# A change to a kernel

A Trainium2 kernel in raw Bass. Each change is traced through the code before it is run; then its result is given, and at the end why.

## The inputs

From the reference program:

~~~python
kernel_name = 'mk_decoder_postln_d1_seqx_r8_c48b53'
~~~

The reference program's inputs, by name, type and shape:

~~~text
x: float32 [64, 64, 256]
ctx_2048: float32 [64, 64, 256]
itok_BxS_0_1023: int32 [64, 64]
L0_attn_Wq: float32 [256, 2048]
L0_attn_Wk: float32 [256, 2048]
L0_attn_Wv: float32 [256, 2048]
L0_attn_Wproj: float32 [2048, 256]
L0_attn_q_rms_w: float32 [128]
L0_attn_k_rms_w: float32 [128]
L0_attn_subln_w: float32 [128]
L0_xattn_W_kvc: float32 [256, 64]
L0_xattn_W_dq: float32 [256, 96]
L0_xattn_W_uq: float32 [96, 2048]
L0_xattn_W_qr: float32 [96, 1024]
L0_xattn_W_uk: float32 [64, 2048]
L0_xattn_W_kr: float32 [64, 64]
L0_xattn_W_uv: float32 [64, 2048]
L0_xattn_W_o: float32 [2048, 256]
L0_ffn_w_gate: float32 [1024, 256]
L0_ffn_w_up: float32 [1024, 256]
L0_ffn_w_down: float32 [256, 1024]
~~~

## The kernel

This version passes the check below. Parts that the changes do not touch are left out, as marked.

~~~python
import concourse.bass as bass
from concourse import mybir
from concourse.alu_op_type import AluOpType as ALU
from contextlib import ExitStack
F32 = mybir.dt.float32
BF16 = mybir.dt.bfloat16
I32 = mybir.dt.int32
ACT = mybir.ActivationFunctionType
AX = mybir.AxisListType.X
P = 128
B, T, C = 64, 64, 256
TOK = B * T
H, D = 16, 128
CC = C // P
TILE = 512
NT = TOK // TILE
PB = TILE // P
HT = TILE // 2
NB = TOK // P
BT = TILE // T
KVC, QC, R = 64, 96, 64
HP = H // 2
DFF = 1024
FC = DFF // P
EPS = 1e-5
SCALE = (D + R) ** -0.5
NEG = -1e30
EXP_LN = "natural_log_exp_and_others"
LOOKBACK = 8
WCOLS = 3 * CC * D + C
MAGIC = 12582912.0
PASSES = ((0, 0), (0, 1), (1, 0))
def wait(eng, sem, count):
    if not isinstance(count, int) or count > 0:
        eng.wait_ge(sem, count)
def high(tile, rows, lo, hi):
    return tile[rows, lo:hi].bitcast(BF16)[:, 1::2]
def high_of(tile, i):
    return tile[:, i, :].bitcast(BF16)[:, 1::2]
def slots(eng, slot, heads, inner=NT, lags=4, peel_last=False):
    last = heads * inner
    for j in range(inner):
        slot(0, j, j, lambda lag: lag <= j)
    looped = heads - 1 if peel_last else heads
    if looped > 1:
        with eng.Fori(1, looped) as h:
            for j in range(inner):
                slot(h, j, h * inner + j, lambda lag: True)
    for n in range(looped * inner, last):
        slot(heads - 1, n - looped * inner, n, lambda lag: True)
    for j in range(lags - 1):
        slot(heads, j, last + j, lambda lag: lag > j)
def at(tile, i):
    return tile[:, i] if isinstance(i, int) else tile[:, bass.ds(i, 1)].squeeze(1)
def build(nc, a, out):
    ctx = ExitStack()
    with ctx:
        def sem(name):
            return ctx.enter_context(nc.semaphore(name))
        def sb(name, shape, dt, where=ctx):
            return where.enter_context(nc.sbuf_tensor(name, shape, dt))
        X = sb("X", [P, NB, C], F32)
        ident = sb("ident", [P, P], F32)
        eps_col = sb("eps_col", [P, 1], F32)
        late = cross_weights(a, sem, sb)
        norm1, norm2 = (Norm(nc, X, eps_col, sem, sb, tag) for tag in ("ln1", "ln2"))
        with ExitStack() as part:
            self_attention(nc, a, X, norm1, ident, eps_col, late, sem, lambda n, s, d: sb(n, s, d, part), part)
        with ExitStack() as part:
            cross_attention(nc, a, X, norm1, norm2, ident, late, sem, lambda n, s, d: sb(n, s, d, part), part)
        with ExitStack() as part:
            feed_forward(nc, a, X, norm2, eps_col, ident, late, out, sem, lambda n, s, d: sb(n, s, d, part), part)
def self_attention(nc, a, X, norm, ident, eps_col, late, sem, sb, part):
    xT = sb("xT", [P, 2, CC, TOK], BF16)
    W = sb("W", [P, 2, 2, WCOLS], BF16)
    x_stage = late["x_stage"]
    w_stage = sb("w_stage", [P, WCOLS], F32)
    bias = sb("bias", [P, H, T], F32)
    qkw = sb("qkw", [P, 4], F32)
    ones = sb("ones", [P, T], BF16)
    eps_qy = sb("eps_qy", [P, 2, 2 * PB], F32)
    q_sq, k_sq, y_sq = sb("q_sq", [P, TILE], F32), sb("k_sq", [P, TILE], F32), sb("y_sq", [P, TILE], F32)
    q_sql, k_sql, y_sql = sb("q_sql", [P, TILE], BF16), sb("k_sql", [P, TILE], BF16), sb("y_sql", [P, TILE], BF16)
    q, ql = sb("q", [P, 2, TILE], F32), sb("ql", [P, 2, TILE], BF16)
    kh, kl = sb("k_hi", [P, 2, TILE], BF16), sb("k_lo", [P, 2, TILE], BF16)
    rk = sb("rk", [P, 2, HT], F32)
    y, yl = sb("y", [P, TILE], F32), sb("yl", [P, TILE], BF16)
    v, vl = sb("v", [P, 4, TILE], F32), sb("vl", [P, 4, TILE], BF16)
    scores, probs = sb("scores", [P, PB, T], F32), sb("probs", [P, PB, T], F32)
    pth, ptl = sb("pth", [P, HT], BF16), sb("ptl", [P, HT], BF16)
    ntop, total = sb("ntop", [P, PB], F32), sb("total", [P, PB], F32)
# ... lines 92 to 100 stand in the diff
    s_q, s_k, s_v, s_s, s_pt, s_y, s_proj = (sem("a_" + n) for n in ("q", "k", "v", "s", "pt", "y", "proj"))
    s_qss, s_kss, s_yss = sem("a_qss"), sem("a_kss"), sem("a_yss")
    s_qsq, s_ksq, s_ysq = sem("a_qsq"), sem("a_ksq"), sem("a_ysq")
    s_qsql, s_ksql, s_ysql = sem("a_qsql"), sem("a_ksql"), sem("a_ysql")
    s_kln, s_rk, s_srk, s_mean, s_rln, s_r = (sem("a_" + n) for n in ("kln", "rk", "srk", "mean", "rln", "r"))
    s_qe, s_ke, s_ve, s_ye, s_pte = (sem("a_" + n) for n in ("qe", "ke", "ve", "ye", "pte"))
# ... lines 107 to 112 stand in the diff
    STEPS = HL * NT
    def weight(parity, z, i, c):
        return W[:, parity, z, (i * CC + c) * D:(i * CC + c + 1) * D]
    def next_head(g, j):
        last = isinstance(g, int) and HL * g + j // NT + 1 == H
        return HL * g + j // NT + 1 if j % NT in W_AT and not last else None
    with nc.Block() as block:
        @block.sync
        def _(sp):
            xsrc = a["xT"].rearrange("(c p) t -> p c t", p=P)
            def load_x(i):
                sp.dma_start(x_stage[:, i % 2], xsrc[:, :, i * TILE:(i + 1) * TILE]).then_inc(s_xld[i % 2], 16)
# ... lines 125 to 130 stand in the diff
                sp.dma_start(qkw[:, k:k + 1], a["L0_attn_" + n].rearrange("(p o) -> p o", o=1)).then_inc(s_const, 16)
            sp.dma_start(ident[:, :], a["ident"]).then_inc(s_const, 16)
            load_x(1)
            sp.dma_start(bias[:, :, :], a["bias"].rearrange("p (h n) -> p h n", h=H)).then_inc(s_biasld, 16)
            sp.wait_ge(s_wlo, 2)
# ... lines 136 to 145 stand in the diff
            for i in range(2):
                sp.wait_ge(s_xlo, NT - 1 + i)
                sp.dma_start(x_stage[:, i % 2], csrc[:, :, i * TILE:(i + 1) * TILE]).then_inc(late["s_ctx"][i % 2], 16)
            with sp.Fori(2, H) as h:
                sp.wait_ge(s_wlo, 2 * h)
                load_w(h)
        @block.tensor
        def _(pe):
            def project(dst, i, parity, tok):
                last = None
                for c in range(CC):
                    for k, (u, z) in enumerate(PASSES):
                        last = nc.tensor.matmul(dst[:, :], weight(parity, u, i, c), xT[:, z, c, tok],
                                                start=(c == 0 and k == 0), stop=(c == CC - 1 and k == 2))
                return last
            def row_square_sums(col, sq, low):
# ... lines 162 to 168 stand in the diff
                tok = slice(t * TILE, (t + 1) * TILE)
                if has(0):
# ... lines 171 to 183 stand in the diff
                                last = nc.tensor.matmul(svP[:, b * D:(b + 1) * D],
                                                        xT[:, u, c, t * TILE + b * P:t * TILE + (b + 1) * P], weight(parity, z, 2, c),
                                                        start=(c == 0 and i == 0), stop=(c == CC - 1 and i == 2))
                    last.then_inc(s_v, 1)
# ... lines 188 to 193 stand in the diff
                    wait(pe, s_ye, n - 2)
                    for m in range(PB // 2):
                        last = nc.tensor.transpose(pyP[:, m * P:(m + 1) * P], probs[:, 2 * m:2 * m + 2, :].rearrange("q i k -> q (i k)"), ident[:, :])
                    last.then_inc(s_pt, 1)
                if has(3):
                    wait(pe, s_yl, n - 2)
                    wait(pe, s_acc, n - 3)
                    for b in range(PB):
                        for i, (u, z) in enumerate(PASSES):
                            y_part = high(y, slice(None), b * P, (b + 1) * P) if u == 0 else yl[:, b * P:(b + 1) * P]
                            last = nc.tensor.matmul(projP[:, b * C:(b + 1) * C], y_part, W[:, (j - 3) // NT % 2, z, 3 * CC * D:],
                                                    start=(i == 0), stop=(i == 2))
                    last.then_inc(s_proj, 1)
# ... lines 207 to 219 stand in the diff
                    s = (j - 1) % 2
                    wait(pe, s_ql, n)
                    wait(pe, s_kl, n)
                    wait(pe, s_ve, n + 1 if has(0) else n)
                    wait(pe, s_bias, n - 1)
                    q_parts, k_parts = (high_of(q, s), ql[:, s, :]), (kh[:, s, :], kl[:, s, :])
                    for i in range(PB):
                        for k, (u, z) in enumerate(PASSES):
                            for p in range(2):
                                own = slice(p * HT + i * T, p * HT + (i + 1) * T)
                                last = nc.tensor.matmul(svP[p * T:(p + 1) * T, i * T:(i + 1) * T], q_parts[u][:, own], k_parts[z][:, own],
                                                        start=(k == 0), stop=(k == 2))
                    last.then_inc(s_s, 1)
                if has(2):
                    s = (j - 2) % 4
                    wait(pe, s_ptl, n - 1)
                    wait(pe, s_vl, n - 1)
                    p_parts = (pth, ptl)
                    for m in range(PB // 2):
                        for p in range(2):
                            d = slice((2 * p + m) * D, (2 * p + m + 1) * D)
                            col = slice(m * P + p * T, m * P + (p + 1) * T)
                            for k, (u, z) in enumerate(PASSES):
                                for half in range(2):
                                    rows = slice(half * T, (half + 1) * T)
                                    v_part = high(v[:, s, :], rows, d.start, d.stop) if u == 0 else vl[rows, s, d]
                                    last = nc.tensor.matmul(pyP[:, half * TILE + col.start:half * TILE + col.stop], v_part, p_parts[z][rows, col],
                                                            start=(k == 0), stop=(k == 2))
                    last.then_inc(s_y, 1)
            pe.wait_ge(s_init, 1)
            pe.wait_ge(s_const, 4 * 16)
            slots(pe, slot, H // HL, STEPS, peel_last=True)
        @block.scalar
        def _(act):
            def high_x(i):
                act.wait_ge(s_xld[i % 2], 16 * (i // 2 + 1))
                nc.scalar.activation(xT[:, 0, :, i * TILE:(i + 1) * TILE], x_stage[:, i % 2], ACT.Copy).then_inc(s_xhi, 1)
            def high_w(h, parity, part_):
                cols = slice(part_ * WP, (part_ + 1) * WP)
                if part_ == 0:
                    wait(act, s_wsc, h + 1)
                nc.scalar.activation(W[:, parity, 0, cols], w_stage[:, cols], ACT.Copy).then_inc(s_whi, 1)
            def slot(g, j, n, has):
                if has(3):
                    wait(act, s_y, n - 2)
                    wait(act, s_yss, n - 3)
                    by_pair = pyP[:, :].rearrange("d (e x) -> d e x", e=2)[:, :, 0:HT].rearrange("d e (m n) -> d m e n", m=PB // 2)
                    nc.scalar.activation(y_sq[:, :].rearrange("d (m e n) -> d m e n", m=PB // 2, e=2), by_pair, ACT.Square).then_inc(s_ysq, 1)
                    wait(act, s_proj, n - 3)
                    nc.scalar.activation(y[:, :].rearrange("d (m e n) -> d m e n", m=PB // 2, e=2), by_pair, ACT.Copy).then_inc(s_ye, 1)
# ... lines 270 to 276 stand in the diff
                if has(2):
                    wait(act, s_top, n - 1)
                    wait(act, s_pt, n - 2)
                    wait(act, s_eps, n - 2)
                    for b in range(PB):
                        last = nc.scalar.activation(probs[:, b, :], scores[:, b, :], ACT.Exp, bias=ntop[:, b:b + 1], accum_out=total[:, b:b + 1])
                    last.then_inc(s_exp, 1)
                if has(0):
                    wait(act, s_k, n + 1)
# ... lines 286 to 292 stand in the diff
                    wait(act, s_bias, n - 1 if has(2) else n - 2)
                    wait(act, s_acc, n - 3)
                    nc.scalar.activation(r[:, cols], mean_sq[:, cols], ACT.Ln).then_inc(s_rln, 1)
                    wait(act, s_rln, n)
                    nc.scalar.activation(r[:, cols], r[:, cols], ACT.Exp, scale=-0.5).then_inc(s_r, 1)
                if has(2):
                    wait(act, s_pt, n - 1)
                    wait(act, s_y, n - 2)
                    nc.scalar.activation(pth[:, :], pyP[:, 0:HT], ACT.Copy).then_inc(s_pte, 1)
                if has(0):
                    wait(act, s_s, n - 1)
# ... lines 304 to 310 stand in the diff
                    if h is not None:
                        wait(act, s_proj, NT * (h - 1))
                        high_w(h, (j // NT + 1) % 2, W_AT.index(j % NT))
            nc.scalar.preload_act_table_set(EXP_LN)
            act.wait_ge(s_init, 1)
            high_x(0)
            high_w(0, 0, 0)
            high_w(0, 0, 1)
            act.wait_ge(s_qkw, 1)
            slots(act, slot, H // HL, STEPS, peel_last=True)
        @block.vector
        def _(dve):
            def low_x(i):
                dve.wait_ge(s_xhi, i + 1)
                nc.vector.tensor_tensor(xT[:, 1, :, i * TILE:(i + 1) * TILE], x_stage[:, i % 2], xT[:, 0, :, i * TILE:(i + 1) * TILE],
                                        ALU.subtract).then_inc(s_xlo, 1)
            def scale_w(h):
                wait(dve, s_wld, 16 * (h + 1))
                wp = w_stage[:, 3 * CC * D:]
                nc.vector.tensor_scalar(wp, wp, qkw[:, 2:3], None, ALU.mult).then_inc(s_wsc, 1)
            def mask_of(i):
                m = late["mask"][:, i * BT:(i + 1) * BT, :]
                dve.wait_ge(late["s_square"], 2 * i + 2)
                nc.vector.tensor_scalar(m, m, (LOOKBACK / 2) ** 2, NEG, ALU.is_gt, ALU.mult)
            def slot(g, j, n, has):
                if has(2):
                    row = at(bias, HL * g + (j - 2) // NT)
                    if isinstance(n, int) and n == 2:
                        dve.wait_ge(s_biasld, 16)
                    wait(dve, s_s, n - 1)
                    wait(dve, s_rk, n - 1)
                    nc.vector.tensor_tensor(svP[:, 0:HT], svP[:, 0:HT], rk[:, j % 2, :], ALU.mult).then_inc(s_srk, 1)
                    wait(dve, s_srk, n - 1)
                    wait(dve, s_r, n - 1)
                    wait(dve, s_exp, n - 2)
                    for b in range(PB):
                        last = nc.vector.scalar_tensor_tensor(scores[:, b, :], svP[:, b * T:(b + 1) * T], r[:, b:b + 1], row, ALU.mult, ALU.add)
                    last.then_inc(s_bias, 1)
                    wait(dve, s_bias, n - 1)
# ... lines 350 to 357 stand in the diff
                    for b in range(PB):
                        acc = X[:, jj * PB + b, :]
                        last = nc.vector.scalar_tensor_tensor(acc, projP[:, b * C:(b + 1) * C], r[:, PB + b:PB + b + 1], acc, ALU.mult, ALU.add)
                    last.then_inc(s_acc, 1)
                    if isinstance(n, int) and n - 4 >= (H - 1) * NT:
                        wait(dve, s_acc, n - 3)
                        for b in range(PB):
                            norm.statistics(jj * PB + b)
                if has(2):
                    wait(dve, s_exp, n - 1)
                    wait(dve, s_mean, n - 1)
                    nc.vector.scalar_tensor_tensor(eps_qy[:, j % 2, PB:2 * PB], total[:, :], EPS, total[:, :], ALU.mult, ALU.mult).then_inc(s_eps, 1)
                if has(0):
                    wait(dve, s_v, n + 1)
                    wait(dve, s_y, n - 3)
                    nc.vector.tensor_copy(v[:, j % 4, :], svP[:, :]).then_inc(s_ve, 1)
                if has(1) or has(3):
                    cols = slice(0 if has(1) else PB, 2 * PB if has(3) else PB)
                    if has(1):
                        wait(dve, s_qss, n)
                    if has(3):
# ... lines 379 to 385 stand in the diff
                        low_x(j + 1)
                if has(2):
                    wait(dve, s_pte, n - 1)
                    wait(dve, s_y, n - 2)
                    nc.vector.tensor_tensor(ptl[:, :], pyP[:, 0:HT], pth[:, :], ALU.subtract).then_inc(s_ptl, 1)
                if has(0):
                    s = j % 2
                    wait(dve, s_ke, n + 1)
                    wait(dve, s_s, n - 1)
                    nc.vector.scalar_tensor_tensor(kl[:, s, :], kP[:, :], qkw[:, 3:4], kh[:, s, :], ALU.mult, ALU.subtract).then_inc(s_kl, 1)
                    h = next_head(g, j)
                    if h is not None and j % NT == W_AT[0]:
                        scale_w(h)
                if has(0) and isinstance(n, int) and n == j:
                    if j == MASK_AT - 1:
                        dve.wait_ge(late["s_seg"], 3 * 16)
                        nc.vector.tensor_copy(late["segf"][:, :], late["seg"][:, :]).then_inc(late["s_segf"], 1)
                    if MASK_AT < j <= MASK_AT + NT:
                        mask_of(j - MASK_AT - 1)
            nc.vector.memset(ones[:, :], 1.0)
            nc.vector.memset(eps_qy[:, :, :], EPS)
            nc.vector.memset(eps_col[:, :], EPS).then_inc(s_init, 1)
            low_x(0)
            dve.wait_ge(s_const, 4 * 16)
            nc.vector.scalar_tensor_tensor(qkw[:, 3:4], qkw[:, 0:1], D ** -0.5, qkw[:, 1:2],
                                           ALU.mult, ALU.mult).then_inc(s_qkw, 1)
            scale_w(0)
            dve.wait_ge(s_qkw, 1)
            slots(dve, slot, H // HL, STEPS, lags=5, peel_last=True)
        @block.gpsimd
        def _(pool):
            def low_part(dst, src):
                return nc.gpsimd.tensor_tensor(dst[:, :], src[:, :], high(src, slice(None), 0, TILE), ALU.subtract)
            def low_w(h, parity, part_):
                cols = slice(part_ * WP, (part_ + 1) * WP)
                wait(pool, s_whi, 2 * h + part_ + 1)
                nc.gpsimd.tensor_tensor(W[:, parity, 1, cols], w_stage[:, cols], W[:, parity, 0, cols], ALU.subtract).then_inc(s_wlo, 1)
            def square_of_tile(i):
                segf, keys, s_square = late["segf"], late["keys"], late["s_square"]
                m = late["mask"][:, i * BT:(i + 1) * BT, :]
                pool.wait_ge(late["s_segf"], 1)
                nc.gpsimd.tensor_tensor(m, segf[:, i * BT:(i + 1) * BT].unsqueeze(2).to_broadcast([P, BT, T]),
                                        keys[:, :].unsqueeze(1).to_broadcast([P, BT, T]), ALU.subtract).then_inc(s_square, 1)
                pool.wait_ge(s_square, 2 * i + 1)
                nc.gpsimd.tensor_tensor(m, m, m, ALU.mult).then_inc(s_square, 1)
            def slot(g, j, n, has):
                if has(3):
                    wait(pool, s_ysq, n - 2)
                    wait(pool, s_yss, n - 3)
                    low_part(y_sql, y_sq).then_inc(s_ysql, 1)
                    wait(pool, s_ye, n - 2)
                    wait(pool, s_proj, n - 3)
                    low_part(yl, y).then_inc(s_yl, 1)
                if has(0):
                    wait(pool, s_qsq, n + 1)
                    wait(pool, s_qss, n)
                    low_part(q_sql, q_sq).then_inc(s_qsql, 1)
                    wait(pool, s_ksq, n + 1)
                    wait(pool, s_kss, n)
                    low_part(k_sql, k_sq).then_inc(s_ksql, 1)
                    wait(pool, s_qe, n + 1)
                    wait(pool, s_s, n - 1)
                    nc.gpsimd.tensor_tensor(ql[:, j % 2, :], q[:, j % 2, :], high_of(q, j % 2), ALU.subtract).then_inc(s_ql, 1)
                    wait(pool, s_ve, n + 1)
                    wait(pool, s_y, n - 3)
                    nc.gpsimd.tensor_tensor(vl[:, j % 4, :], v[:, j % 4, :], high_of(v, j % 4), ALU.subtract).then_inc(s_vl, 1)
                    h = next_head(g, j)
                    if h is not None:
                        low_w(h, (j // NT + 1) % 2, W_AT.index(j % NT))
                    if isinstance(n, int) and n == j and MASK_AT <= j < MASK_AT + NT:
                        square_of_tile(j - MASK_AT)
            low_w(0, 0, 0)
            low_w(0, 0, 1)
            slots(pool, slot, H // HL, STEPS, peel_last=True)
class Norm:
    def __init__(self, nc, X, eps_col, sem, sb, tag):
        self.nc, self.X, self.eps_col = nc, X, eps_col
        self.stats = sb(tag + "_stats", [P, NB, 6], F32)
        self.mean, self.var = sb(tag + "_mean", [P, NB], F32), sb(tag + "_var", [P, NB], F32)
        self.gap, self.rstd, self.shift = (sb(f"{tag}_{n}", [P, NB], F32) for n in ("gap", "rstd", "shift"))
        self.s_stats, self.s_small, self.s_ln, self.s_rstd, self.s_shift = (sem(f"{tag}_{n}") for n in ("stats", "small", "ln", "rstd", "shift"))
    def statistics(self, block):
        return self.nc.vector.bn_stats(at(self.stats, block), at(self.X, block)).then_inc(self.s_stats, 1)
# ... lines 469 to 479 left out
    def roots(self, act):
        act.wait_ge(self.s_small, 6)
        self.nc.scalar.activation(self.rstd[:, :], self.var[:, :], ACT.Ln, bias=self.eps_col[:, :]).then_inc(self.s_ln, 1)
        act.wait_ge(self.s_ln, 1)
        self.nc.scalar.activation(self.rstd[:, :], self.rstd[:, :], ACT.Exp, scale=-0.5).then_inc(self.s_rstd, 1)
# ... lines 485 to 487 left out
    def by_vector(self, block):
        x = self.X[:, block, :]
        return self.nc.vector.tensor_scalar(x, x, self.mean[:, block:block + 1], self.rstd[:, block:block + 1], ALU.subtract, ALU.mult)
    def by_scalar(self, block):
        x = self.X[:, block, :]
        return self.nc.scalar.activation(x, x, ACT.Identity, bias=self.shift[:, block:block + 1], scale=self.rstd[:, block:block + 1])
def cross_weights(a, sem, sb):
    x_stage = sb("x_stage", [P, 2, CC, TILE], F32)
    okv = sb("okv", [P, H * (C + 2 * KVC)], F32)
    wo = okv[:, 0:H * C].rearrange("p (h n) -> p h n", h=H)
    ukT = okv[:, H * C:H * (C + KVC)].rearrange("p (h n) -> p h n", h=H)
    uvT = okv[:, H * (C + KVC):].rearrange("p (h n) -> p h n", h=H)
    uqT = sb("uqT", [P, H, QC], F32)
    qr, qrs = sb("qr", [QC, H * R], F32), sb("qrs", [QC, H * R], F32)
# ... lines 502 to 516 left out
def prepare_cross(nc, a, norm, ident, late, sem, own, qc, kh, KV, WQ, WB):
    X = norm.X
# ... lines 519 to 522 left out
    def ps(name, n=TILE):
        return own.enter_context(nc.psum_tensor(name, [P, n], F32))
# ... lines 525 to 530 left out
    kvP, tkP, krP, qcP = ps("kvP"), ps("tkP"), ps("krP"), ps("qcP")
    xtP = ps("xtP", CC * TILE)
    foldP = [ps("fold0"), ps("fold1")]
# ... lines 534 to 553 left out
    with nc.Block() as block:
        @block.sync
        def _(sp):
            src = a["ctxT"].rearrange("(c p) t -> p c t", p=P)
            for i in range(2, NT):
                sp.wait_ge(s_clo, i - 1)
                sp.dma_start(stage[:, i % 2], src[:, :, i * TILE:(i + 1) * TILE]).then_inc(s_ctx[i % 2], 16)
        @block.tensor
        def _(pe):
            pe.wait_ge(s_ld, late["weights"])
            for k in range(SLOTS):
# ... lines 565 to 578 left out
                if 0 <= m < NT:
                    pe.wait_ge(s_norm, m + 1)
                    wait(pe, s_xlo, m)
                    for c in range(CC):
                        for b in range(PB):
                            last = nc.tensor.transpose(xtP[:, c * TILE + b * P:c * TILE + (b + 1) * P],
                                                       X[:, m * PB + b, c * P:(c + 1) * P], ident[:, :])
# ... lines 586 to 614 left out
        def _(act):
            act.wait_ge(s_ld, late["weights"])
            norm.roots(act)
            for k in range(SLOTS):
                t, e, m = k - 1, k - 2, k - LAG_X
                if k < NT:
                    act.wait_ge(s_ctx[k % 2], 16 * (k // 2 + 1))
                    wait(act, s_tk, k - 1)
                    nc.scalar.activation(ctxT[:, k % 2, 0], stage[:, k % 2], ACT.Copy).then_inc(s_chi, 1)
                for i in plain_of_slot.get(k, ()):
                    src, dst = plain[i]
                    nc.scalar.activation(dst(0), src, ACT.Copy).then_inc(s_phi, 1)
                if 0 <= e < NT:
                    act.wait_ge(s_turn, e + 1)
                    wait(act, s_rope, e)
                    nc.scalar.activation(turned_lo[:, :], turned[R:P, :], ACT.Copy).then_inc(s_turn_lo, 1)
                if 0 <= m - 1 < NT:
                    act.wait_ge(s_qc, m)
                    nc.scalar.activation(qc[0:QC, 0, (m - 1) * TILE:m * TILE], qcP[0:QC, :], ACT.Copy).then_inc(s_qhi, 1)
                if 0 <= e < NT:
                    act.wait_ge(s_rope, e + 1)
                    nc.scalar.activation(kh[:, 0, e * TILE:(e + 1) * TILE], kf[:, e % 2, :], ACT.Copy).then_inc(s_khi, 1)
                if 0 <= m < NT:
                    act.wait_ge(s_xt, m + 1)
                    wait(act, s_qc, m - 1)
                    nc.scalar.activation(x1T[:, m % 2, 0], xtP[:, :].rearrange("p (c t) -> p c t", c=CC), ACT.Copy).then_inc(s_xhi, 1)
                if 0 <= t < NT:
                    act.wait_ge(s_kv, t + 1)
                    wait(act, s_klo, t - 1)
                    nc.scalar.activation(kf[0:KVC, t % 2, :], kvP[0:KVC, :], ACT.Copy).then_inc(s_kf, 1)
                    act.wait_ge(s_tk, t + 1)
                    tk = tkP[:, 0:PB * KVC].rearrange("p (b k) -> p b k", b=PB)
                    nc.scalar.activation(KV[0:T, t * PB:(t + 1) * PB, 0:KVC], tk[0:T], ACT.Copy)
                    nc.scalar.activation(KV[T:P, t * PB:(t + 1) * PB, KVC:P], tk[T:P], ACT.Copy).then_inc(s_KV, 1)
                if k < len(folds):
                    act.wait_ge(s_fold, k + 1)
                    nc.scalar.activation(fold_dst(k, 0), fold_src(k), ACT.Copy).then_inc(s_fhi, 1)
        @block.vector
        def _(dve):
            norm.moments(dve)
            dve.wait_ge(norm.s_rstd, 1)
            for k in range(SLOTS):
# ... lines 657 to 670 left out
                if 0 <= m - 1 < NT:
                    tok = slice((m - 1) * TILE, m * TILE)
                    dve.wait_ge(s_qhi, m)
                    nc.vector.tensor_tensor(qc[0:QC, 1, tok], qcP[0:QC, :], qc[0:QC, 0, tok], ALU.subtract).then_inc(s_qlo, 1)
# ... lines 675 to 707 left out
def cross_attention(nc, a, X, norm, next_norm, ident, late, sem, sb, part):
# ... lines 709 to 725 left out
    def ps(name, n=TILE):
        return part.enter_context(nc.psum_tensor(name, [P, n], F32))
    qP = [ps("xq0"), ps("xq1"), ps("xq2")]
    sP, ptP, oP = ps("xsP"), ps("xptP"), ps("xoP")
    projP = ps("xprojP", PB * C)
    s_q, s_s, s_pt, s_o, s_proj = (sem("c_" + n) for n in ("q", "s", "pt", "o", "proj"))
    s_lat, s_rot, s_qh, s_ql, s_bias, s_top, s_exp, s_inv, s_norm = (sem("c_" + n) for n in ("lat", "rot", "qh", "ql", "bias", "top", "exp", "inv", "norm"))
    s_pte, s_oe, s_ol, s_acc = (sem("c_" + n) for n in ("pte", "oe", "ol", "acc"))
    with nc.Block() as block:
        @block.sync
        def _(sp):
            for k, name in enumerate(("wgT", "wuT", "wdT")):
                cols = CC * DFF
                src = a[name].rearrange("(c p) n -> p c n", p=P)
                dst = late["okv"][:, k * cols:(k + 1) * cols].rearrange("p (c n) -> p c n", n=src.shape[2])
                sp.dma_start(dst, src).then_inc(late["s_ffn"], 16)
        @block.tensor
        def _(pe):
            def slot(g, j, n, has):
                if has(2):
# ... lines 746 to 749 left out
                    for b in range(BT):
                        key = slice(jj * TILE + b * T, jj * TILE + (b + 1) * T)
# ... lines 752 to 755 left out
                if has(0):
                    wait(pe, s_lat, n)
                    wait(pe, s_rot, n)
                    for k in range(3):
                        for i, (u, z) in enumerate(PASSES):
                            last = nc.tensor.matmul(qP[k][:, :], at(WQ[:, u, :, k], g), qc[:, z, j * TILE:(j + 1) * TILE],
                                                    start=(i == 0), stop=(i == 2))
                        last.then_inc(s_q, 1)
# ... lines 764 to 776 left out
                if has(5):
# ... lines 778 to 780 left out
                    for b in range(PB):
                        for i, (u, z) in enumerate(PASSES):
                            o_part = high(oT, slice(None), b * P, (b + 1) * P) if u == 0 else oTl[:, b * P:(b + 1) * P]
# ... lines 784 to 787 left out
        def _(act):
            def slot(g, j, n, has):
                if has(5):
# ... lines 791 to 794 left out
                    for i in range(2):
                        for par in range(2):
                            last = nc.scalar.activation(dst[i * KVC:(i + 1) * KVC, :, par, :], src[par * KVC:(par + 1) * KVC, :, i, :], ACT.Copy)
                    last.then_inc(s_oe, 1)
                if has(0):
                    wait(act, s_q, 3 * n + 1)
                    wait(act, s_s, n - 1)
                    for i in range(2):
                        last = nc.scalar.activation(qh[0:KVC, j % 2, :, i, :], qP[0][i * KVC:(i + 1) * KVC, :].rearrange("p (b t) -> p b t", b=BT),
                                                    ACT.Copy, scale=SCALE)
                    last.then_inc(s_lat, 1)
                if has(2):
# ... lines 807 to 810 left out
                    for b in range(BT):
                        last = nc.scalar.activation(probs[:, s, b, :], scores[:, b, :], ACT.Exp, bias=ntop[:, b:b + 1], accum_out=total[:, b:b + 1])
                    last.then_inc(s_exp, 1)
                if has(3):
                    wait(act, s_pt, n - 2)
                    wait(act, s_o, n - 3)
                    nc.scalar.activation(probsT[:, :], ptP[:, :], ACT.Copy).then_inc(s_pte, 1)
                k = j - 3
                if isinstance(n, int) and n >= HP * NT and 0 <= k < 3:
                    wait(act, late["s_ffn"], 3 * 16)
                    wait(act, s_q, 3 * HP * NT)
                    wait(act, late["s_abs"], k)
                    cols = CC * DFF
                    nc.scalar.activation(qc[:, 0, 0:cols], late["okv"][:, k * cols:(k + 1) * cols], ACT.Abs,
# ... lines 825 to 828 left out
        def _(dve):
            def slot(g, j, n, has):
# ... lines 831 to 834 left out
                if has(6):
                    acc = X[:, ((j - 6) % NT) * PB:((j - 6) % NT + 1) * PB, :]
# ... lines 837 to 839 left out
                    if isinstance(n, int) and n >= HP * NT:
# ... lines 841 to 851 left out
                if has(0):
                    wait(dve, s_qh, n)
                    for k in range(2):
                        wait(dve, s_q, 3 * n + 2 + k)
                        last = nc.vector.tensor_tensor(turn[:, k], qP[1 + k][:, :].rearrange("p (b t) -> p b t", b=BT),
# ... lines 857 to 860 left out
                    for i in range(2):
                        rows = slice(i * R, (i + 1) * R)
# ... lines 863 to 866 left out
        def _(pool):
            def slot(g, j, n, has):
# ... lines 869 to 872 left out
                if has(5):
                    wait(pool, s_oe, n - 4)
                    wait(pool, s_proj, n - 5)
                    nc.gpsimd.tensor_tensor(oTl[:, :], oT[:, :], high(oT, slice(None), 0, TILE), ALU.subtract).then_inc(s_ol, 1)
# ... lines 877 to 884 left out
def feed_forward(nc, a, X, norm, eps_col, ident, late, out, sem, sb, part):
    last_norm = Norm(nc, X, eps_col, sem, sb, "ln3")
# ... lines 887 to 892 left out
    with ExitStack() as own:
# ... lines 894 to 898 left out
        ones = tmp("onesf", [P, P])
# ... lines 900 to 903 left out
        s_ones, s_sum, s_wsc, s_winv, s_wm, s_wr, s_wdone = (sem("q_" + n) for n in ("ones", "sum", "wsc", "winv", "wm", "wr", "wdone"))
        s_norm, s_max, s_sc, s_inv, s_xs, s_t, s_te = (sem("q_" + n) for n in ("norm", "max", "sc", "inv", "xs", "t", "te"))
        WEIGHTS_AT = 0
        with nc.Block() as block:
            @block.scalar
            def _(act):
# ... lines 910 to 912 left out
                for m in range(NT + 1):
                    if m < NT:
                        act.wait_ge(s_inv, m + 1)
                        wait(act, s_t, m - 1)
                        for b in range(PB):
                            n = m * PB + b
                            last = nc.scalar.activation(xs[:, m % 2, b, :], X[:, n, :], ACT.Identity, bias=magic[:, :], scale=xinv[:, n:n + 1])
                        last.then_inc(s_xs, 1)
                    if m >= 1:
                        act.wait_ge(s_t, m)
                        nc.scalar.activation(xqT[:, :, (m - 1) * TILE:m * TILE], tP[(m - 1) % 2][:, :].rearrange("p (c t) -> p c t", c=CC),
                                             ACT.Copy, bias=-MAGIC).then_inc(s_te, 1)
                    k = m - WEIGHTS_AT
                    if 0 <= k < 3:
                        act.wait_ge(s_winv, 1)
                        nc.scalar.activation(wf[k], wf[k], ACT.Identity, bias=magic[:, :], scale=winv[:, k:k + 1]).then_inc(s_wm, 1)
            @block.vector
            def _(dve):
                nc.vector.memset(ones[:, :], 1.0)
# ... lines 932 to 934 left out
                for m in range(NT):
                    blocks = slice(m * PB, (m + 1) * PB)
# ... lines 937 to 940 left out
                    nc.vector.tensor_reduce(xsc[:, blocks], X[:, blocks, :], AX, ALU.max, apply_absolute_value=True).then_inc(s_max, 1)
                    dve.wait_ge(s_max, m + 1)
                    nc.vector.tensor_scalar(xsc[:, blocks], xsc[:, blocks], EPS, 1.0 / 127.0, ALU.max, ALU.mult).then_inc(s_sc, 1)
                    dve.wait_ge(s_sc, m + 1)
                    nc.vector.reciprocal(xinv[:, blocks], xsc[:, blocks]).then_inc(s_inv, 1)
# ... lines 946 to 959 left out
            def _(pe):
                pe.wait_ge(s_ones, 1)
                nc.tensor.matmul(sumP[:, 0:3], ones[:, :], late["w_sums"][:, :], start=True, stop=True).then_inc(s_sum, 1)
# ... lines 963 to 983 left out
    def column(tile, n):
        return tile[:, n:n + 1] if isinstance(n, int) else tile[:, bass.ds(n, 1)]
    with nc.Block() as block:
        @block.tensor
        def _(pe):
            def slot(g, j, n, has):
                if has(0):
                    for w, dst, free, ready in ((wg, gP, s_sig, s_g), (wu, uP, s_h, s_u)):
                        wait(pe, free, n)
                        for f in range(DFF // TILE):
                            for c in range(CC):
                                x = xqT[:, c, n * P:(n + 1) * P] if isinstance(n, int) else xqT[:, c, bass.ds(n * P, P)]
# ... lines 996 to 1012 left out
        def _(act):
            def slot(g, j, n, has):
                if has(0):
                    wait(act, s_g, n + 1)
                    wait(act, s_h, n - 1)
                    nc.scalar.activation(sig[:, j % 2, :], gP[:, :], ACT.Sigmoid, scale=column(gsc, n)).then_inc(s_sig, 1)
                if has(1):
# ... lines 1020 to 1022 left out
                    nc.scalar.activation(hm[:, s, :], hs[:, s, :], ACT.Identity, bias=magic[:, :], scale=hinv[:, jj:jj + 1]).then_inc(s_hm, 1)
                if has(2):
                    wait(act, s_t, n - 1)
                    wait(act, s_dn, n - 3)
                    nc.scalar.activation(hqT[:, j % 2, :], tP[:, :], ACT.Copy, bias=-MAGIC).then_inc(s_te, 1)
# ... lines 1028 to 1036 left out
        def _(sp):
            dst = out.rearrange("(n p) c -> p n c", p=P)
            for m in range(NT):
                blocks = slice(m * PB, (m + 1) * PB)
                sp.wait_ge(s_ndve, m + 1)
                sp.wait_ge(s_nact, m + 1)
                sp.dma_start(dst[:, blocks, :], X[:, blocks, :]).then_inc(s_out, 16)
            sp.wait_ge(s_out, 16 * NT)
        @block.vector
        def _(dve):
            def slot(g, j, n, has):
# ... lines 1048 to 1060 left out
                if has(3):
# ... lines 1062 to 1064 left out
                    x = at(X, n - 3)
# ... lines 1066 to 1075 left out
def constants():
    import numpy as np
    dist = (np.arange(P)[:, None] % T) - np.arange(T)[None, :]
    slopes = np.array([2.0 ** (-8.0 * (h + 1) / H) for h in range(H)])
    bias = np.where(dist[:, None, :] >= 0, -dist[:, None, :] * slopes[None, :, None], NEG).reshape(P, H * T)
# ... lines 1081 to 1086 left out
    return {"ident": np.eye(P, dtype=np.float32), "bias": bias.astype(np.float32),
            "rope": rope.astype(np.float32), "keys": keys.astype(np.float32)}
def kernel(**inputs):
# ... lines 1090 to 1098 left out
    heads = [np.asarray(inputs["L0_attn_" + n]).reshape(CC, P, H, D).transpose(2, 1, 0, 3).reshape(H, P, CC * D) for n in ("Wq", "Wk", "Wv")]
    arrays["wqkvp"] = np.concatenate(heads + [np.asarray(inputs["L0_attn_Wproj"]).reshape(H, D, C)], axis=2).reshape(H * P, WCOLS)
# ... lines 1101 to 1105 left out
    arrays["qrs"] = W_qr.reshape(QC, H, R)[:, :, swap].reshape(QC, H * R)
# ... lines 1107 to 1117 left out
~~~

## The check

Each version is built for the chip and then run in the instruction-level simulator with its race detector on. The run must end, and the outputs must be finite and agree with the reference within bounds. A version can fail by a data race, a semaphore race, a deadlock, NaN or inf, wrong values, a read of memory that it has not written, or a refusal by the build. The simulator fills memory that was never written with NaN and refuses most reads of bytes that still belong to an earlier tile.

## Change 1, to the kernel above

~~~diff
--- before.py
+++ after.py
@@ -92,9 +92,10 @@
     mean_sq, r = sb("mean_sq", [P, 2 * PB], F32), sb("r", [P, 2 * PB], F32)
     def ps(name, n=TILE):
         return part.enter_context(nc.psum_tensor(name, [P, n], F32))
-    qkssP, kP, svP, qyssP = ps("qkssP"), ps("kP"), ps("svP"), ps("qyssP")
+    qP, kP, svP, ssP = ps("qP"), ps("kP"), ps("svP"), ps("ssP")
     pyP, projP = ps("pyP", 2 * TILE), ps("projP", PB * C)
-    s_const, s_init, s_qkw, s_biasld, s_xtok = (sem("a_" + n) for n in ("const", "init", "qkw", "biasld", "xtok"))
+    s_const, s_init, s_qkw, s_biasld = (sem("a_" + n) for n in ("const", "init", "qkw", "biasld"))
+    s_xtok = [sem("a_xtok0"), sem("a_xtok1")]
     s_xld = [sem("a_xld0"), sem("a_xld1")]
     s_xhi, s_xlo = sem("a_xhi"), sem("a_xlo")
     s_wld, s_wsc, s_whi, s_wlo = sem("a_wld"), sem("a_wsc"), sem("a_whi"), sem("a_wlo")
@@ -107,6 +108,7 @@
     s_ql, s_kl, s_vl, s_yl, s_ptl = (sem("a_" + n) for n in ("ql", "kl", "vl", "yl", "ptl"))
     s_bias, s_top, s_exp, s_eps, s_acc = (sem("a_" + n) for n in ("bias", "top", "exp", "eps", "acc"))
     MASK_AT = NT - 1
+    KS = TILE // 2
     W_AT = (4, 5)
     WP = WCOLS // len(W_AT)
     HL = 8
@@ -125,6 +127,9 @@
             def load_w(h):
                 sp.dma_start(w_stage[:, :], a["wqkvp"][h * P:(h + 1) * P, :] if isinstance(h, int)
                              else a["wqkvp"][bass.ds(h * P, P), :]).then_inc(s_wld, 16)
+            def load_tokens(i):
+                blocks = slice(i * PB, (i + 1) * PB)
+                sp.dma_start(X[:, blocks, :], a["x"].rearrange("(n p) c -> p n c", p=P)[:, blocks, :]).then_inc(s_xtok[i % 2], 16)
             load_x(0)
             load_w(0)
             for k, n in enumerate(("q_rms_w", "k_rms_w", "subln_w")):
@@ -136,10 +141,12 @@
             load_w(1)
             sp.wait_ge(s_xlo, 1)
             load_x(2)
-            sp.dma_start(X[:, :, :], a["x"].rearrange("(n p) c -> p n c", p=P)).then_inc(s_xtok, 16)
             for i in range(3, NT):
+                load_tokens(i - 3)
                 sp.wait_ge(s_xlo, i - 1)
                 load_x(i)
+            for i in range(NT - 3, NT):
+                load_tokens(i)
             for dst, src, signal in late["loads"]:
                 sp.dma_start(dst, src).then_inc(signal, 16)
             csrc = a["ctxT"].rearrange("(c p) t -> p c t", p=P)
@@ -162,7 +169,7 @@
                 last = None
                 for b in range(PB):
                     for i, part_ in enumerate((high(sq, slice(None), b * P, (b + 1) * P), low[:, b * P:(b + 1) * P])):
-                        last = nc.tensor.matmul(qyssP[:, col + b:col + b + 1], part_, ones[:, 0:1], start=(i == 0), stop=(i == 1))
+                        last = nc.tensor.matmul(ssP[:, col + b:col + b + 1], part_, ones[:, 0:1], start=(i == 0), stop=(i == 1))
                 return last
             def slot(g, j, n, has):
                 t, parity = j % NT, j // NT % 2
@@ -171,13 +178,14 @@
                     if isinstance(n, int) and n == t:
                         wait(pe, s_xlo, t + 1)
                     if t == 0:
-                        wait(pe, s_wlo, 2 * (HL * g + j // NT + 1))
+                        wait(pe, s_wlo, 2 * (HL * g + j // NT) + 1)
                     wait(pe, s_qe, n)
-                    wait(pe, s_kln, n)
-                    project(qkssP, 0, parity, tok).then_inc(s_q, 1)
+                    project(qP, 0, parity, tok).then_inc(s_q, 1)
                     wait(pe, s_kl, n)
                     project(kP, 1, parity, tok).then_inc(s_k, 1)
                     wait(pe, s_bias, n - 1)
+                    if t == 0:
+                        wait(pe, s_wlo, 2 * (HL * g + j // NT + 1))
                     for b in range(PB):
                         for c in range(CC):
                             for i, (u, z) in enumerate(PASSES):
@@ -188,6 +196,7 @@
                 if has(3):
                     wait(pe, s_ysql, n - 2)
                     wait(pe, s_mean, n - 1)
+                    wait(pe, s_kln, n if has(0) else H * NT)
                     row_square_sums(PB, y_sq, y_sql).then_inc(s_yss, 1)
                 if has(2):
                     wait(pe, s_exp, n - 1)
@@ -207,13 +216,13 @@
                 if has(0):
                     wait(pe, s_qsql, n + 1)
                     wait(pe, s_mean, n)
+                    wait(pe, s_kln, n)
                     row_square_sums(0, q_sq, q_sql).then_inc(s_qss, 1)
                     wait(pe, s_ksql, n + 1)
-                    wait(pe, s_qe, n + 1)
                     for z in range(2):
                         for p in range(2):
                             cols = slice(p * HT, (p + 1) * HT)
-                            last = nc.tensor.matmul(qkssP[p * T:(p + 1) * T, 0:HT], ones[:, :], k_sql[:, cols] if z else high(k_sq, slice(None), cols.start, cols.stop),
+                            last = nc.tensor.matmul(ssP[p * T:(p + 1) * T, KS:KS + HT], ones[:, :], k_sql[:, cols] if z else high(k_sq, slice(None), cols.start, cols.stop),
                                                     start=(z == 0), stop=(z == 1))
                     last.then_inc(s_kss, 1)
                 if has(1):
@@ -270,7 +279,7 @@
                 if has(0):
                     wait(act, s_q, n + 1)
                     wait(act, s_qss, n)
-                    by_half = qkssP[:, :].rearrange("d (p i t) -> d p i t", p=2, i=PB)
+                    by_half = qP[:, :].rearrange("d (p i t) -> d p i t", p=2, i=PB)
                     nc.scalar.activation(q_sq[:, :].rearrange("d (i p t) -> d p i t", p=2, i=PB), by_half, ACT.Square).then_inc(s_qsq, 1)
                     if isinstance(n, int) and n == j and j + 1 < NT:
                         high_x(j + 1)
@@ -286,7 +295,7 @@
                     wait(act, s_kss, n)
                     nc.scalar.activation(k_sq[:, :], kP[:, :], ACT.Square).then_inc(s_ksq, 1)
                     wait(act, s_s, n - 1)
-                    nc.scalar.activation(q[:, j % 2, :], qkssP[:, :], ACT.Copy).then_inc(s_qe, 1)
+                    nc.scalar.activation(q[:, j % 2, :], qP[:, :], ACT.Copy).then_inc(s_qe, 1)
                 if has(1) or has(3):
                     cols = slice(0 if has(1) else PB, 2 * PB if has(3) else PB)
                     wait(act, s_mean, n)
@@ -304,7 +313,7 @@
                     nc.scalar.activation(kh[:, j % 2, :], kP[:, :], ACT.Copy, scale=qkw[:, 3:4]).then_inc(s_ke, 1)
                     wait(act, s_kss, n + 1)
                     wait(act, s_srk, n - 1)
-                    nc.scalar.activation(rk[:, j % 2, :], qkssP[:, 0:HT], ACT.Ln, bias=eps_col[:, :], scale=1.0 / D).then_inc(s_kln, 1)
+                    nc.scalar.activation(rk[:, j % 2, :], ssP[:, KS:KS + HT], ACT.Ln, bias=eps_col[:, :], scale=1.0 / D).then_inc(s_kln, 1)
                     wait(act, s_kln, n + 1)
                     nc.scalar.activation(rk[:, j % 2, :], rk[:, j % 2, :], ACT.Exp, scale=-0.5).then_inc(s_rk, 1)
                     h = next_head(g, j)
@@ -350,8 +359,8 @@
                     nc.vector.tensor_reduce(ntop[:, :], scores[:, :, :], AX, ALU.max, negate=True).then_inc(s_top, 1)
                 if has(4):
                     jj = (j - 4) % NT
-                    if isinstance(n, int) and n == 4:
-                        dve.wait_ge(s_xtok, 16)
+                    if isinstance(n, int) and 4 <= n < 4 + NT:
+                        dve.wait_ge(s_xtok[n % 2], 16 * ((n - 4) // 2 + 1))
                     wait(dve, s_proj, n - 3)
                     wait(dve, s_r, n - 1)
                     wait(dve, s_acc, n - 4)
@@ -379,7 +388,7 @@
                         wait(dve, s_yss, n - 2)
                         wait(dve, s_eps, n - 2)
                     wait(dve, s_rln, n - 1)
-                    nc.vector.scalar_tensor_tensor(mean_sq[:, cols], qyssP[:, cols], 1.0 / D, eps_qy[:, (j - 3) % 2, cols],
+                    nc.vector.scalar_tensor_tensor(mean_sq[:, cols], ssP[:, cols], 1.0 / D, eps_qy[:, (j - 3) % 2, cols],
                                                    ALU.mult, ALU.add).then_inc(s_mean, 1)
                 if has(0) and isinstance(n, int) and n == j:
                     if j + 1 < NT:
~~~

### Trace

Step 1. The hunks in order.
- PSUM: `qkssP` becomes `qP` and `qyssP` becomes `ssP`. `s_xtok` becomes two semaphores.
- `KS = 256`: the k square sums move to `ssP[:, 256:512]`.
- Sync: `load_tokens(i)` fills 4 blocks of `X` and signals `s_xtok[i % 2]`. The single X load is split into eight.
- `row_square_sums` writes `ssP`.
- PE slot: `s_wlo` is awaited in two stages, `s_kln, n` goes from the q projection, and q goes to `qP`.
- PE has(3): a new `s_kln` wait comes before the y sums.
- PE q sums wait `s_kln, n`. The k sums drop `s_qe, n + 1` and write `ssP`.
- ACT reads `qP` twice, and its Ln reads `ssP[:, KS:KS + HT]`.
- DVE waits `s_xtok[n % 2]` in slots 4 to 11, and its mean reads `ssP`.

Step 2. Space and shapes. `qP, kP, svP, ssP` take 4 banks, `pyP` takes 2 and `projP` (1024 fp32) takes 2, so 8 in all, as before. The k sums span columns 256 to 256 + 256 = 512, ending exactly at the bank's end. The q and y sums use columns 0:8, so no bytes overlap. No SBUF tensor is added.

Step 3. Accumulation bits in `ssP`. Each q or y column runs start then stop before the next column. The k groups start once on partitions 0-63 and once on 64-127, which are different quadrants, and then both accumulate. The Trainium skill's PSUM page says a first matmul clears bits over the bank and written quadrants, not data. No group of another kind is open between these, so finished q and y sums survive the k starts.

Step 4. Does early use of the weights read unwritten bytes? `WCOLS = 3*2*128 + 256 = 1024` and `WP = 512`. Wq is columns 0:256 and Wk is 256:512, both in part 0. Pool's low part 0 for head h raises `s_wlo` to 2h+1, exactly the new first wait. Wv starts at 512 in part 1, and the `2*(h+1)` wait now stands before it. The output weights are also in part 1 and are read later on the same in-order PE. Head 0 waits 1 then 2; head 15 waits 31 then 32. Closed.

Step 5. Is `qP` free when PE projects again? ACT reads it for Square and then for the copy that increments `s_qe`. PE waits `s_qe, n`. The removed `s_kln` wait guarded the k sums that used to sit in this bank, and they have gone; so has the reason for `s_qe, n + 1` before them.

Step 6. `ssP`, PE against its readers. In slot n PE's y sums wait mean n-1 and kln n. Its q sums wait mean n and kln n, and the k sums follow in PE order. DVE's mean in slot n+1 waits qss n+1, and from slot 3 yss, issued after the previous k sums. In slots 1 and 2 yss is absent, but DVE has first waited `s_v, n + 1`, whose matmul follows the previous k sums; matmuls complete in program order. In the tail the y sums wait kln 128, the final Ln's count.

Step 7. `ssP`, ACT's Ln against DVE's mean. From slot 3 the mean follows yss, which waited for the preceding Ln. In slot 2 DVE has waited `s_exp, 1`, raised by ACT after its slot 1 Ln. In slot 1 the waits are v 2 and qss 1, and PE reached v 2 through qe 1 and kl 1, both independent of kln 1. So mean 1 and Ln 1 are two reads of one bank with no printed order. The bytes are disjoint. Ln may start once kss 1 fires, while PE must still run 12 matmuls of 512 columns plus 24 of 128 before v 2. Overlap in time is therefore unlikely, though it remains a lesser risk.

Step 8. Can the kln waits lock? PE slot n needs kln n from ACT slot n-1, which needs kss n (PE slot n-1) and srk n-2 (DVE slot n-1). All lie earlier, and the old code asked for kln n even sooner in the PE slot. No cycle.

Step 9. The token loads. Sync runs: i=3 issues tokens 0, waits xlo 2, load_x(3); i=4 issues tokens 1, waits xlo 3; i=5 issues tokens 2, waits xlo 4; i=6 issues tokens 3, waits xlo 5; i=7 issues tokens 4, waits xlo 6; then 5, 6, 7. Coverage is right: `X` blocks 0:32 are all loaded. `s_xtok[0]` gets tokens 0, 2, 4, 6, and `s_xtok[1]` gets 1, 3, 5, 7. DVE waits at n=4: `[0]` ≥ 16; n=5: `[1]` ≥ 16; n=6: `[0]` ≥ 32; n=11: `[1]` ≥ 64. The totals reach 64, so nothing hangs.

Step 10. Is tokens 0 known to have landed before tokens 2 is issued? The only wait on `s_xtok` is DVE's. Tokens 2 needs only `s_xlo` ≥ 3, from `low_x(2)` in DVE slot 1. Tokens 4 needs `s_xlo` ≥ 5, from slot 3. DVE's first `s_xtok[0]` wait is in slot 4. So tokens 0 and 2, or tokens 2 and 4, can be in flight together on one semaphore before anyone has waited on it.

Step 11. Does the issuing queue close that? All three are issued from sync. The DMA page of the Trainium skill says completion is not FIFO per issuing engine, and that with two DMAs in flight on one semaphore, a count of 16 may be made up of both DMAs' engine increments. `dve.wait_ge(s_xtok[0], 16)` could therefore be met by increments of tokens 2 while tokens 0 is incomplete, unless DVE already knows tokens 0 complete from an earlier wait. The neighbour `s_xld[i % 2]` differs: `load_x(i)` waits `s_xlo, i - 1`, so load i-2 has been consumed before its semaphore is reused. The token loads have no such wait. The old single load signalled once.

Step 12. Other token waits. Tokens 3 (after xlo 4, DVE slot 2) can be in flight beside tokens 1, so `[1]` raises the same question. The final statistics need `X` after all accumulations, which follow these waits.

Step 13. Weighing. Bank layout, weights, accumulation bits and progress hold up. The slot 1 pair of reads is a weak risk. The likely fault is the token semaphore, on which two DMAs can be in flight with no wait between them. If it is real, it stands in the synchronisation structure even where timing gives right values. The forecast is a semaphore race reported on `a_xtok0` or `a_xtok1`; the dependent data race on `X` is its consequence. Some doubt remains over whether the detector treats same-queue DMA completions as ordered.

Verdict before the run: it fails with a semaphore race (chance of passing: 27 in 100).

### Result

The version failed with a data race.

~~~text
PsumBankConflict: PSUM bank conflict (core 0): DVE READ(ssP) and the earlier Activation READ(ssP) both use PSUM bank 3, partitions 0-31, and nothing orders them: the earlier instruction is Activation instruction #9 and engine DVE is only synchronized with Activation instructions through #8.
Prior Instruction I-17834 : ACT Activation wait:S[a_kss]>=1 out=[dt.float32@rk_set:[[512, 128], [1, 256]]] in=[dt.float32@ssP_set+256:[[512, 128], [1, 256]], dt.float32@eps_col_set:[[1, 128], [1, 1]], 0.0078125, 0] func=ActivationFunctionType.Ln  update:S[a_kln]++1
Current Instruction I-22536 : DVE TensorScalarPtr wait:S[a_qss]>=1 out=[dt.float32@mean_sq_set:[[8, 128], [1, 4]]] in=[dt.float32@ssP_set:[[512, 128], [1, 4]], 0.0078125, dt.float32@eps_qy_set:[[16, 128], [1, 4]]] op0=AluOpType.mult reverse0=False op1=AluOpType.add reverse1=False apply_transpose=False is_tensor_scalar_addr=False is_scalar_tensor_tensor=True is_tensor_tensor_scan=False negate_second_output=False  update:S[a_mean]++1
~~~

## Trying a fix

Step 7 names it: DVE's slot 1 mean (`a_qss` >= 1) and ACT's slot 0 Ln (`a_kss` >= 1, instruction #9) both read bank 3, DVE knowing only #8. DVE must wait for the Ln before its mean. Steps 10 to 12's token increments get an ordering too, at issue.

~~~diff
--- before.py
+++ after.py
@@ -129,4 +129,5 @@
                              else a["wqkvp"][bass.ds(h * P, P), :]).then_inc(s_wld, 16)
             def load_tokens(i):
+                wait(sp, s_xtok[i % 2], 16 * (i // 2))
                 blocks = slice(i * PB, (i + 1) * PB)
                 sp.dma_start(X[:, blocks, :], a["x"].rearrange("(n p) c -> p n c", p=P)[:, blocks, :]).then_inc(s_xtok[i % 2], 16)
@@ -385,4 +386,5 @@
                     if has(1):
                         wait(dve, s_qss, n)
+                        wait(dve, s_kln, n)
                     if has(3):
                         wait(dve, s_yss, n - 2)
~~~

DVE's mean now follows Ln n; the next Ln already follows this mean through PE's q sums. ACT raises `s_kln` to n in slot n-1 from earlier work, so no cycle appears. Each token load waits for its predecessor on the same semaphore, so later increments follow the counted ones; those waits depend only on DMA completion. No semaphore or memory is added. The remaining risk is another ordering lost with the removed PE waits. Chance of passing: 88 in 100.

The patched version passed the check.

The pass confirms the bank order; it does not test the token hunk alone, and the patched version was not run on a chip. The `s_kln` wait cures the conflict and is redundant from slot 2 on. The `s_xtok` waits also put the token loads of steps 10 to 12 in order, but they give up overlap between same-parity token loads and hold back the `load_x` calls queued behind them on sync.

## Why change 1 failed

The deciding rule is on the Trainium skill's PSUM page: two engines collide by bank and 32-partition quadrant, read against read included, at disjoint columns too. Before the change `qkssP` and `qyssP` were separate banks, and the `s_kln` wait ahead of the q projection put the Ln before v 2.

On a chip, overlapping reads raise an error and can return wrong data. PE's 36 matmuls make overlap unlikely, not impossible; not run.

The trace in hindsight. Step 7 had the exact pair but closed with "Overlap in time is therefore unlikely, though it remains a lesser risk". Elapsed time counts for nothing with a race detector, which asks for a chain of waits, and step 7 had shown that none exists. "The bytes are disjoint" does not matter within one bank and quadrant. The pair is unordered on every run, so step 13 should have ranked it first.

Steps 10 to 12 put the forecast on `s_xtok[i % 2]`. The failing run reported the bank conflict and nothing about the tokens, and the patched version orders those loads, so neither run shows what the check makes of the shared semaphores. The concern comes from the DMA page: with two DMAs in flight on one semaphore, increments of the later load can fill the count of 16. Step 13 named its doubt about same-queue completions but still let the verdict rest on them.

To carry over. When a change puts two PSUM results in one bank or moves a wait later, check every pair of engines that touch the same 32-partition quadrant of that bank, reads against reads and the first slots included. Require a chain of waits between them, not a long stretch of work.
